# A change to a kernel

A Trainium2 kernel in Tile for eight cores. Each change is traced through the code before it is run; then its result is given, and at the end why.

## The inputs

From the reference program:

~~~python
kernel_name = 'mk_seq_preln_d1_jaxref_r4_938cf9'
~~~

The reference program's inputs, by name, type and shape, before any split over the cores:

~~~text
L0_attn_hidden_states: bfloat16 [8, 512, 512]
L0_attn_wq_a: bfloat16 [384, 512]
L0_attn_q_norm_w: bfloat16 [384]
L0_attn_wq_b: bfloat16 [3072, 384]
L0_attn_wkv_a: bfloat16 [192, 512]
L0_attn_kv_norm_w: bfloat16 [128]
L0_attn_wkv_b: bfloat16 [4096, 128]
L0_attn_wo: bfloat16 [512, 2048]
L0_ffn_gate_w: bfloat16 [512, 1536]
L0_ffn_up_w: bfloat16 [512, 1536]
L0_ffn_down_w: bfloat16 [1536, 512]
L0_ffn_gate_scale: bfloat16 [1536]
L0_ffn_up_scale: bfloat16 [1536]
L0_ffn_down_scale: bfloat16 [512]
~~~

## The kernel

This version passes the check below.

~~~python
import numpy as np
import ml_dtypes
from concourse import mybir
from concourse.masks import make_identity
ACT = mybir.ActivationFunctionType
ALU = mybir.AluOpType
AX = mybir.AxisListType
BF = mybir.dt.bfloat16
F32 = mybir.dt.float32
U16 = mybir.dt.uint16
ALL = ("core_a", "core_b", "hbm")
GROUPS = [list(range(8))]
SCALE = float(1.0 / np.sqrt(192.0))
def input_shard_spec():
    return {
        "L0_attn_hidden_states": (ALL, None, None),
        "L0_attn_wq_b": (ALL, None),
        "L0_attn_wkv_b": (ALL, None),
        "L0_attn_wo": (None, ALL),
        "L0_ffn_gate_w": (None, ALL),
        "L0_ffn_up_w": (None, ALL),
        "L0_ffn_down_w": (None, ALL),
        "L0_ffn_down_scale": (ALL,),
    }
def rope_tables():
    inv = 1.0 / 10000.0 ** (np.arange(0, 64, 2, dtype=np.float32) / 64)
    f = np.outer(np.arange(512, dtype=np.float32), inv).astype(np.float32)
    c, s = np.cos(f), np.sin(f)
    d = np.arange(128) % 64
    qc = c[:, d // 2].T
    qs = s[:, d // 2].T * np.where(d % 2 == 0, -1.0, 1.0)[:, None]
    qtab = np.stack([qc, qs], 1).astype(ml_dtypes.bfloat16)
    kc = c.reshape(4, 128, 32).transpose(1, 0, 2)
    ks = s.reshape(4, 128, 32).transpose(1, 0, 2)
    ktab = np.ascontiguousarray(np.stack([kc, ks], 1).astype(np.float32))
    return np.ascontiguousarray(qtab), ktab
def kernel(tc, ins, outs):
    nc = tc.nc
    V, S, G, T = nc.vector, nc.scalar, nc.gpsimd, nc.tensor
    ET = mybir.EngineType
    out = outs[0]
    xin = ins["L0_attn_hidden_states"]
    qtab_d, ktab_d = rope_tables()
    qtab_d = nc.inline_tensor(qtab_d, name="qtab_c")
    ktab_d = nc.inline_tensor(ktab_d, name="ktab_c")
    with (
        tc.sbuf_pool(name="w", bufs=1) as wp,
        tc.sbuf_pool(name="t", bufs=2) as tp,
        tc.sbuf_pool(name="big", bufs=1) as bp,
        tc.psum_pool(name="ps", bufs=1) as pp,
        tc.manual_schedule(engines={ET.PE, ET.Pool, ET.SP}),
    ):
        def psm(shape, dt, name):
            return pp.tile(shape, dt, name=name, tag="m", bufs=2)
        def pssc(shape, dt, name):
            return pp.tile(shape, dt, name=name, tag="sc", bufs=2)
        def psu(shape, dt, name):
            return pp.tile(shape, dt, name=name, tag="u", bufs=1)
        x = wp.tile([128, 4, 512], BF, name="x")
        wqb = wp.tile([128, 3, 384], BF, name="wqb")
        wkvb = wp.tile([128, 4, 128], BF, name="wkvb")
        wqa = bp.tile([128, 3, 512], BF, name="wqa", offset=16384 + 9216)
        wkva = bp.tile([128, 2, 512], BF, name="wkva", offset=16384 + 12288)
        vecs = wp.tile([30, 128], BF, name="vecs")
        wo = wp.tile([128, 4, 256], BF, name="wo")
        ktab = wp.tile([128, 2, 4, 32], F32, name="ktab")
        qtab = wp.tile([128, 2, 512], BF, name="qtab")
        wf = bp.tile([128, 2304], BF, name="wf", offset=16384)
        dsc = wp.tile([128, 64], BF, name="dsc")
        src = ins["L0_attn_wq_b"]
        kvn = ins["L0_attn_kv_norm_w"][:].rearrange("(a b) -> a b", b=128)
        for t in range(2):
            nc.sync.dma_start(out=x[:, t, :], in_=xin[0, t * 128:(t + 1) * 128, :])
        nc.scalar.dma_start(out=wqb[:, 0:2, :], in_=src[:, :].rearrange("(h p) c -> p h c", h=2)[0:128, :, :])
        nc.scalar.dma_start(out=wkvb[:], in_=ins["L0_attn_wkv_b"][:, :].rearrange("(j p) r -> p j r", p=128))
        nc.sync.dma_start(out=wqb[0:64, 2, :], in_=src[128:192, :])
        nc.sync.dma_start(out=wqb[64:128, 2, :], in_=src[320:384, :])
        nc.scalar.dma_start(out=vecs[0:3, :], in_=ins["L0_attn_q_norm_w"][:].rearrange("(a b) -> a b", b=128))
        nc.scalar.dma_start(out=vecs[3:4, :], in_=kvn)
        nc.scalar.dma_start(out=vecs[4:6, :].rearrange("a (b c) -> a b c", b=2), in_=kvn[0, :].rearrange("(a c) -> a c", a=2).unsqueeze(1).to_broadcast([2, 2, 64]))
        for t in range(2, 4):
            nc.sync.dma_start(out=x[:, t, :], in_=xin[0, t * 128:(t + 1) * 128, :])
        nc.sync.dma_start(out=wqa[:], in_=ins["L0_attn_wq_a"][:, :].rearrange("(t p) d -> p t d", p=128))
        nc.sync.dma_start(out=wkva[:, 0, :], in_=ins["L0_attn_wkv_a"][0:128, :])
        nc.sync.dma_start(out=wkva[0:64, 1, :], in_=ins["L0_attn_wkv_a"][128:192, :])
        nc.sync.dma_start(out=vecs[6:18, :], in_=ins["L0_ffn_gate_scale"][:].rearrange("(a b) -> a b", b=128))
        nc.sync.dma_start(out=vecs[18:30, :], in_=ins["L0_ffn_up_scale"][:].rearrange("(a b) -> a b", b=128))
        nc.sync.dma_start(out=ktab[:], in_=ktab_d[:, :, :, :])
        nc.sync.dma_start(out=wo[:], in_=ins["L0_attn_wo"][:, :].rearrange("(t p) d -> p t d", p=128))
        nc.sync.dma_start(out=qtab[:], in_=qtab_d[:, :, :])
        nc.sync.dma_start(out=dsc[:], in_=ins["L0_ffn_down_scale"][:].partition_broadcast(128))
        nc.sync.dma_start(out=wf[:, 0:768].rearrange("p (k i) -> p k i", k=4), in_=ins["L0_ffn_gate_w"][:, :].rearrange("(k p) i -> p k i", p=128))
        nc.sync.dma_start(out=wf[:, 768:1536].rearrange("p (k i) -> p k i", k=4), in_=ins["L0_ffn_up_w"][:, :].rearrange("(k p) i -> p k i", p=128))
        nc.sync.dma_start(out=wf[:, 1536:2304].rearrange("p (k i) -> p k i", k=12), in_=ins["L0_ffn_down_w"][:, :].rearrange("(k p) i -> p k i", p=128))
        ident = wp.tile([128, 128], BF, name="ident")
        make_identity(nc, ident[:])
        mhalf = wp.tile([128, 1], F32, name="mhalf")
        V.memset(mhalf[:], -0.5)
        WA = wp.tile([128, 8, 1152], BF, name="WA")
        WB = wp.tile([128, 8, 1024], BF, name="WB")
        WC = wp.tile([128, 36, 8, 64], BF, name="WC")
        WG = WC[:, 0:12, :, :].rearrange("p a b c -> p (a b c)").rearrange("p (k r i) -> p k r i", k=4, r=8)
        WU = WC[:, 12:24, :, :].rearrange("p a b c -> p (a b c)").rearrange("p (k r i) -> p k r i", k=4, r=8)
        WD = WC[:, 24:36, :, :]
        WGf = WG.rearrange("p k r i -> p k (r i)")
        WUf = WU.rearrange("p k r i -> p k (r i)")
        WDf = WD.rearrange("p k r i -> p k (r i)")
        def rsqrt(dst, src, mul, eps):
            V.tensor_scalar(dst, src, mul, eps, ALU.mult, ALU.add)
            G.tensor_tensor(dst, dst, mhalf[:].to_broadcast(list(dst.shape)), ALU.pow)
        def ln_tile(xsrc, xh, xT, mv, rs, t):
            st = tp.tile([128, 6], F32, name="bnst")
            V.bn_stats(st[:], xsrc[:, t, :])
            V.bn_aggr(mv[:, t, :], st[:])
            rsqrt(rs[:, t:t + 1], mv[:, t, 1:2], 1.0, 1e-5)
            V.tensor_scalar(xh[:, t, :], xsrc[:, t, :], mv[:, t, 0:1], rs[:, t:t + 1], ALU.subtract, ALU.mult)
        def ln_trans(xh, xT, t):
            ps = psm([128, 4, 128], BF, "xTp")
            for k in range(4):
                T.transpose(ps[:, k, :], xh[:, t, k * 128:(k + 1) * 128], ident[:])
            V.tensor_copy(xT[:, t, :, :], ps[:])
        xh = wp.tile([128, 4, 512], BF, name="xh")
        xT = wp.tile([128, 4, 4, 128], BF, name="xT")
        mv = wp.tile([128, 4, 2], F32, name="mv")
        rs = wp.tile([128, 4], F32, name="rs")
        ln_tile(x, xh, xT, mv, rs, 0)
        ln_tile(x, xh, xT, mv, rs, 1)
        vec = wp.tile([128, 30], F32, name="vec")
        qnw, kvnw, kvlo, kvhi = vec[:, 0:3], vec[:, 3:4], vec[:, 4:5], vec[:, 5:6]
        gsc, usc = vec[:, 6:18], vec[:, 18:30]
        vp = psm([128, 30], BF, "vp")
        T.transpose(vp[:], vecs[0:30, :], ident[0:30, 0:30])
        V.tensor_copy(vec[:], vp[:])
        payA = wp.tile([128, 3, 3, 128], BF, name="payA")
        qn_b = qnw.unsqueeze(1).unsqueeze(3)
        for h in range(2):
            ps = pssc([128, 3, 128], F32, "wqk")
            for c in range(3):
                T.matmul(ps[:, c, :], wqb[:, h, c * 128:(c + 1) * 128], wkvb[:, 2 * h, :], start=True, stop=True)
            V.tensor_tensor(payA[:, 0:2, :, h * 64:(h + 1) * 64], ps[:].rearrange("p c (s m) -> p s c m", s=2), qn_b.to_broadcast([128, 2, 3, 64]), ALU.mult)
        ps = psu([128, 3, 128], BF, "wpe")
        for c in range(3):
            T.transpose(ps[:, c, :], wqb[:, 2, c * 128:(c + 1) * 128], ident[:])
        V.tensor_tensor(payA[:, 2, :, :], ps[:], qnw.unsqueeze(2).to_broadcast([128, 3, 128]), ALU.mult)
        ln_tile(x, xh, xT, mv, rs, 2)
        ln_tile(x, xh, xT, mv, rs, 3)
        cc_cm = tc.collective(replica_groups=GROUPS, shared_outs=[WA[:], WB[:], WC[:]], sems=3)
        cc = cc_cm.__enter__()
        inc = cc.remote_dma_broadcast_einops(WA[:], payA[:].rearrange("p a b c -> p (a b c)"), remote_sem=cc.sems[0], repeat="R p f -> S p R f")
        cc.wait_inc(cc.sems[0], inc, acquire=[WA[:]])
        waT = wp.tile([128, 4, 576], BF, name="waT")
        for k in range(4):
            ps = psm([128, 576], BF, "waTp")
            ks = slice(k * 128, (k + 1) * 128)
            for t in range(3):
                T.transpose(ps[:, t * 128:(t + 1) * 128], wqa[:, t, ks], ident[:])
            T.transpose(ps[:, 384:512], wkva[:, 0, ks], ident[:])
            T.transpose(ps[:, 512:576], wkva[0:64, 1, ks], ident[0:64, 0:64])
            S.copy(waT[:, k, :], ps[:])
        qh = wp.tile([128, 4, 384], BF, name="qh")
        kvt = wp.tile([128, 4, 129], BF, name="kvt")
        G.memset(kvt[:, :, 128:129], 1.0)
        kpr = wp.tile([128, 4, 2, 64], BF, name="kpr")
        ss = wp.tile([128, 2, 4], F32, name="ss")
        qcT = wp.tile([128, 3, 4, 128], BF, name="qcT")
        psk = psu([128, 2, 512], F32, "psk")
        psqs = [pssc([128, 2, 512], F32, "psq%d" % i) for i in range(2)]
        def lora(t):
            psq = psqs[t // 2][:, t % 2, 0:384]
            pk = psk[:, t // 2, (t % 2) * 192:(t % 2) * 192 + 192]
            for k in range(4):
                T.matmul(psq, xT[:, t, k, :], waT[:, k, 0:384], start=(k == 0), stop=(k == 3))
            for k in range(4):
                T.matmul(pk, xT[:, t, k, :], waT[:, k, 384:576], start=(k == 0), stop=(k == 3))
            junk = tp.tile([128, 384], BF, name="junk")
            S.activation(junk[:], psq, ACT.Square, accum_out=ss[:, 0, t:t + 1], scale=float(384 ** -0.5))
            S.activation(junk[:, 0:128], pk[:, 0:128], ACT.Square, accum_out=ss[:, 1, t:t + 1], scale=float(128 ** -0.5))
            rsqrt(ss[:, :, t:t + 1], ss[:, :, t:t + 1], 1.0, 1e-6)
            V.tensor_scalar(qh[:, t, :], psq, ss[:, 0, t:t + 1], None, ALU.mult)
            V.tensor_scalar(kvt[:, t, 0:128], pk[:, 0:128], ss[:, 1, t:t + 1], None, ALU.mult)
        def lora_trans(t):
            ps = psm([128, 3, 128], BF, "qcTp")
            for c in range(3):
                T.transpose(ps[:, c, :], qh[:, t, c * 128:(c + 1) * 128], ident[:])
            S.copy(qcT[:, :, t, :], ps[:])
        ln_trans(xh, xT, 0)
        ln_trans(xh, xT, 1)
        lora(0)
        ln_trans(xh, xT, 2)
        lora(1)
        ln_trans(xh, xT, 3)
        lora(2)
        lora_trans(0)
        lora(3)
        lora_trans(1)
        lora_trans(2)
        kt = [wp.tile([128, 4, 32], F32, name="kt%d" % i) for i in range(4)]
        for a in range(2):
            sl = slice(2 * a, 2 * a + 2)
            kp = psk[:, a, 0:384].rearrange("p (t m) -> p t m", t=2)
            ev, od = kp[:, :, 128:192:2], kp[:, :, 129:192:2]
            V.tensor_tensor(kt[0][:, sl, :], ev, ktab[:, 0, sl, :], ALU.mult)
            V.tensor_tensor(kt[1][:, sl, :], od, ktab[:, 1, sl, :], ALU.mult)
            V.tensor_tensor(kt[2][:, sl, :], ev, ktab[:, 1, sl, :], ALU.mult)
            V.tensor_tensor(kt[3][:, sl, :], od, ktab[:, 0, sl, :], ALU.mult)
            for d in range(2):
                V.tensor_tensor(kpr[:, sl, d, 0:64:2], kt[0][:, sl, :], kt[1][:, sl, :], ALU.subtract)
                V.tensor_tensor(kpr[:, sl, d, 1:64:2], kt[2][:, sl, :], kt[3][:, sl, :], ALU.add)
        lora_trans(3)
        kdup = wp.tile([128, 4, 2, 2, 64], BF, name="kdup")
        for d in range(2):
            G.tensor_copy(kdup[:, :, :, d, :], kvt[:, :, 0:128].rearrange("p t (s m) -> p t s m", s=2))
        KT = wp.tile([128, 3, 512], BF, name="KT")
        for s_ in range(3):
            ps = psm([128, 512], BF, "KTp")
            for t in range(4):
                src_ = kpr[:, t, :, :] if s_ == 2 else kdup[:, t, s_, :, :]
                T.transpose(ps[:, t * 128:(t + 1) * 128], src_.rearrange("p a b -> p (a b)"), ident[:])
            if s_ == 2:
                V.tensor_copy(KT[:, 2, :], ps[:])
            else:
                V.tensor_scalar(KT[:, s_, :], ps[:], kvlo if s_ == 0 else kvhi, None, ALU.mult)
        qs = bp.tile([128, 8, 2, 512], BF, name="qs", offset=0)
        qp = wp.tile([128, 8, 512], BF, name="qp")
        UT = bp.tile([128, 16, 512], BF, name="UT", offset=16384)
        rinv = wp.tile([128, 16, 4], F32, name="rinv")
        WAv = WA[:].rearrange("p r (s c m) -> p r s c m", s=3, c=3)
        qcTf = qcT[:].rearrange("p c t m -> p c (t m)")
        swap = [i ^ 1 for i in range(32)]
        Ps = {}
        def QPpe(j):
            ps = psm([128, 512], F32, "qpp")
            for c in range(3):
                T.matmul(ps[:], WAv[:, j, 2, c, :], qcTf[:, c, :], start=(c == 0), stop=(c == 2))
            xb = tp.tile([128, 512], BF, name="xb")
            V.tensor_copy(xb[:], ps[:])
            xs = tp.tile([128, 512], BF, name="xs")
            V.stream_shuffle(xs[:], xb[:], swap)
            V.tensor_tensor(xb[:], xb[:], qtab[:, 0, :], ALU.mult)
            V.tensor_tensor(xs[:], xs[:], qtab[:, 1, :], ALU.mult)
            V.tensor_tensor(qp[:, j, :], xb[:], xs[:], ALU.add)
        def QPn(j, s_):
            ps = psm([128, 512], F32, "qnp")
            for c in range(3):
                T.matmul(ps[:], WAv[:, j, s_, c, :], qcTf[:, c, :], start=(c == 0), stop=(c == 2))
            S.copy(qs[:, j, s_, :], ps[:])
        def SC(j, kts):
            if j not in Ps:
                Ps[j] = tp.tile([128, 4, 2, 512], BF, name="P", bufs=2)
            for k in kts:
                ks = slice(k * 128, (k + 1) * 128)
                sc = pssc([128, 2, 512], F32, "sc")
                for i in range(3):
                    rhs = qp[:, j, :] if i == 2 else qs[:, j, i, :]
                    for a in range(2):
                        T.matmul(sc[:, a, :], KT[64 * a:64 * a + 64, i, ks], rhs[64 * a:64 * a + 64, :], start=(i == 0), stop=(i == 2))
                S.activation(Ps[j][:, k, :, :], sc[:], ACT.Exp, scale=SCALE)
        uns = {}
        def AV(j, a):
            h = 2 * j + a
            u = psu([128, 2, 512], F32, "u")
            for q in range(4):
                o = (q % 2) * 129
                for k in range(4):
                    T.matmul(u[:, q // 2, o:o + 129], Ps[j][:, k, a, q * 128:(q + 1) * 128], kvt[:, k, :], start=(k == 0), stop=(k == 3))
            uv = u[:, :, 0:258].rearrange("p a (b c) -> p a b c", b=2)
            rv = rinv[:, h, :].rearrange("p (a b) -> p a b", a=2)
            V.reciprocal(rv.unsqueeze(3), uv[:, :, :, 128:129])
            un = tp.tile([128, 2, 2, 128], BF, name="un")
            V.tensor_tensor(un[:], uv[:, :, :, 0:128], rv.unsqueeze(3).to_broadcast([128, 2, 2, 128]), ALU.mult)
            uns[h] = un
        def TR(j, a):
            h = 2 * j + a
            un = uns[h]
            ps = psm([128, 512], BF, "uTp")
            for q in range(4):
                T.transpose(ps[:, q * 128:(q + 1) * 128], un[:, q // 2, q % 2, :], ident[:])
            V.tensor_copy(UT[:, h, :], ps[:])
        x1 = wp.tile([128, 4, 512], F32, name="x1")
        ops = {}
        def OP(t, hs, fin=False):
            if t not in ops:
                ops[t] = psm([128, 512], F32, "op")
            for h in hs:
                T.matmul(ops[t][:], UT[:, h, t * 128:(t + 1) * 128], WB[:, h // 2, (h % 2) * 512:(h % 2 + 1) * 512], start=(h == 0), stop=(h == 15))
            if fin:
                V.tensor_tensor(x1[:, t, :], ops[t][:], x[:, t, :], ALU.add)
        payB = wp.tile([128, 2, 512], BF, name="payB")
        def PB(h):
            ps = psm([128, 512], BF, "wot")
            for t in range(4):
                T.transpose(ps[:, t * 128:(t + 1) * 128], wo[:, t, h * 128:(h + 1) * 128], ident[:])
            woT = tp.tile([128, 512], BF, name="woT")
            V.tensor_copy(woT[:], ps[:])
            ps2 = psm([128, 512], F32, "wov")
            T.matmul(ps2[:], wkvb[:, 2 * h + 1, :], woT[:], start=True, stop=True)
            V.tensor_scalar(payB[:, h, :], ps2[:], kvnw, None, ALU.mult)
        QPpe(0)
        QPn(0, 0)
        QPn(0, 1)
        SC(0, (0, 1))
        QPpe(1)
        PB(0)
        SC(0, (2, 3))
        PB(1)
        QPn(1, 0)
        QPn(1, 1)
        inc = cc.remote_dma_broadcast_einops(WB[:], payB[:].rearrange("p a b -> p (a b)"), remote_sem=cc.sems[1], repeat="R p f -> S p R f")
        cc.wait_inc(cc.sems[1], inc, acquire=[WB[:]])
        payC = wp.tile([128, 2304], BF, name="payC")
        we = bp.tile([128, 2304], U16, name="we", offset=16384 + 4608)
        wt = bp.tile([128, 2304], F32, name="wt", offset=32768)
        V.tensor_single_scalar(we[:], wf[:].bitcast(U16), 0x7F80, ALU.bitwise_and)
        wm = we[:].bitcast(BF)
        V.tensor_scalar(wm, wm, 2.0 ** -6, 1.5 * 2.0 ** 20, ALU.max, ALU.mult)
        G.tensor_tensor(wt[:], wf[:], wm, ALU.add)
        G.tensor_tensor(payC[:], wt[:], wm, ALU.subtract)
        dview = payC[:, 1536:2304].rearrange("p (k i) -> p k i", k=12)
        G.tensor_tensor(dview, dview, dsc[:].unsqueeze(1).to_broadcast([128, 12, 64]), ALU.mult)
        inc = cc.remote_dma_broadcast_einops(WG, payC[:, 0:768].rearrange("p (k i) -> p k i", k=4), remote_sem=cc.sems[2], repeat="R p k i -> S p k R i")
        inc += cc.remote_dma_broadcast_einops(WU, payC[:, 768:1536].rearrange("p (k i) -> p k i", k=4), remote_sem=cc.sems[2], repeat="R p k i -> S p k R i")
        inc += cc.remote_dma_broadcast_einops(WD, payC[:, 1536:2304].rearrange("p (k i) -> p k i", k=12), remote_sem=cc.sems[2], repeat="R p k i -> S p k R i")
        cc.wait_inc(cc.sems[2], inc, acquire=[WC[:]])
        cc_cm.__exit__(None, None, None)
        for j in range(1, 8):
            SC(j, (0, 1))
            if j >= 2:
                TR(j - 2, 1)
            if j < 7:
                QPpe(j + 1)
            AV(j - 1, 0)
            SC(j, (2, 3))
            TR(j - 1, 0)
            if j < 7:
                QPn(j + 1, 0)
            AV(j - 1, 1)
            if j < 7:
                QPn(j + 1, 1)
        OP(0, range(0, 10))
        TR(6, 1)
        AV(7, 0)
        OP(0, range(10, 13))
        AV(7, 1)
        TR(7, 0)
        OP(0, range(13, 15))
        TR(7, 1)
        OP(0, range(15, 16), True)
        x2 = wp.tile([128, 4, 512], BF, name="x2", tag="xh")
        x2T = wp.tile([128, 4, 4, 128], BF, name="x2T", tag="xT")
        mv2 = wp.tile([128, 4, 2], F32, name="mv2")
        rs2 = wp.tile([128, 4], F32, name="rs2")
        ln_tile(x1, x2, x2T, mv2, rs2, 0)
        OP(1, range(16), True)
        ln_tile(x1, x2, x2T, mv2, rs2, 1)
        OP(2, range(16), True)
        ln_tile(x1, x2, x2T, mv2, rs2, 2)
        ln_trans(x2, x2T, 0)
        ln_trans(x2, x2T, 1)
        OP(3, range(16), True)
        ln_tile(x1, x2, x2T, mv2, rs2, 3)
        F = bp.tile([128, 12, 512], BF, name="F", offset=32768)
        def GU(hf, ip):
            gu = pssc([128, 2, 2, 256], F32, "gu")
            for i2 in range(2):
                i = 2 * ip + i2
                is_ = slice(i * 128, (i + 1) * 128)
                for w_, W_ in enumerate((WGf, WUf)):
                    for k in range(4):
                        T.matmul(gu[:, i2, w_, :], W_[:, k, is_], x2T[:, 2 * hf:2 * hf + 2, k, :], start=(k == 0), stop=(k == 3))
                sg = tp.tile([128, 256], BF, name="sg")
                S.activation(sg[:], gu[:, i2, 0, :], ACT.Silu, scale=gsc[:, i:i + 1])
                V.scalar_tensor_tensor(F[:, i, hf * 256:(hf + 1) * 256], gu[:, i2, 1, :], usc[:, i:i + 1], sg[:], ALU.mult, ALU.mult)
        y = wp.tile([128, 4, 512], BF, name="y", tag="waT")
        def DN(t):
            ps = psm([128, 512], F32, "dn")
            for i in range(12):
                T.matmul(ps[:], F[:, i, t * 128:(t + 1) * 128], WDf[:, i, :], start=(i == 0), stop=(i == 11))
            V.tensor_tensor(y[:, t, :], ps[:], x1[:, t, :], ALU.add)
        for ip in range(6):
            GU(0, ip)
            if ip == 1:
                ln_trans(x2, x2T, 2)
                ln_trans(x2, x2T, 3)
        DN(0)
        DN(1)
        for ip in range(6):
            GU(1, ip)
        DN(2)
        DN(3)
        Y = bp.tile([128, 8, 2048], BF, name="Y", offset=0)
        with tc.collective(replica_groups=GROUPS, shared_outs=[Y[:]], sems=1) as cc:
            inc = cc.remote_dma_broadcast_einops(Y[:], y[:].rearrange("p t d -> p (t d)"), remote_sem=cc.sems[0], repeat="R p f -> S p R f")
            cc.wait_inc(cc.sems[0], inc, acquire=[Y[:]])
        for r in range(8):
            nc.sync.dma_start(out=out[r, :, :].rearrange("(t p) d -> p t d", p=128), in_=Y[:, r, :].rearrange("p (t d) -> p t d", t=4))
~~~

## The check

Each version is built for the chip and then run in the instruction-level simulator with its race detector on. The run must end, and the outputs must be finite and agree with the reference within bounds. A version can fail by a data race, a semaphore race, a deadlock, NaN or inf, wrong values, a read of memory that it has not written, or a refusal by the build. The simulator fills memory that was never written with NaN and refuses most reads of bytes that still belong to an earlier tile. Tile gives a tile its slot at its first write; tiles of one tag take their slots in the order in which the code first writes them, while other ready work may be reordered; a deadlock over slots is found when the kernel is built. The race detector takes semaphore waits and drains, with what follows from them, as order. Queue order serves between TensorE's matmuls and transposes, except in the row-tile case below; on another engine it does not order a compute instruction's write after an earlier compute instruction's read, whatever the distance. It also counts as data races, when nothing orders them, two engines on one PSUM bank and 32-partition quadrant, reads included; two matmuls from different row tiles of one tiling mode into one bank and quadrant; and two Pool instructions in which different Q7 cores both read or both write the same 16 partitions, the cores being counted from each operand's start partition. A wait on an engine's compute instruction covers its earlier compute instructions. Most reads of SBUF or PSUM bytes last written under another tensor's name are refused, padding included.

## Change 1, to the kernel above

~~~diff
--- before.py
+++ after.py
@@ -2,6 +2,7 @@
 import ml_dtypes
 from concourse import mybir
 from concourse.masks import make_identity
+from concourse.libnrt import PhysicalAddress, get_dma_mask_from_physical, logical_to_physical_core_id
 ACT = mybir.ActivationFunctionType
 ALU = mybir.AluOpType
 AX = mybir.AxisListType
@@ -30,8 +31,9 @@
     qc = c[:, d // 2].T
     qs = s[:, d // 2].T * np.where(d % 2 == 0, -1.0, 1.0)[:, None]
     qtab = np.stack([qc, qs], 1).astype(ml_dtypes.bfloat16)
-    kc = c.reshape(4, 128, 32).transpose(1, 0, 2)
-    ks = s.reshape(4, 128, 32).transpose(1, 0, 2)
+    d = np.arange(64)
+    kc = c[:, d // 2].reshape(4, 128, 64).transpose(1, 0, 2)
+    ks = (s[:, d // 2] * np.where(d % 2 == 0, -1.0, 1.0)).reshape(4, 128, 64).transpose(1, 0, 2)
     ktab = np.ascontiguousarray(np.stack([kc, ks], 1).astype(np.float32))
     return np.ascontiguousarray(qtab), ktab
 def kernel(tc, ins, outs):
@@ -48,54 +50,50 @@
         tc.sbuf_pool(name="t", bufs=2) as tp,
         tc.sbuf_pool(name="big", bufs=1) as bp,
         tc.psum_pool(name="ps", bufs=1) as pp,
-        tc.manual_schedule(engines={ET.PE, ET.Pool, ET.SP}),
+        tc.manual_schedule(),
     ):
-        def psm(shape, dt, name):
-            return pp.tile(shape, dt, name=name, tag="m", bufs=2)
-        def pssc(shape, dt, name):
-            return pp.tile(shape, dt, name=name, tag="sc", bufs=2)
-        def psu(shape, dt, name):
-            return pp.tile(shape, dt, name=name, tag="u", bufs=1)
+        uid = [0]
+        def PS(bank, shape, dt=F32):
+            uid[0] += 1
+            return pp.tile(shape, dt, name="ps%d" % uid[0], offset=bank * 2048)
         x = wp.tile([128, 4, 512], BF, name="x")
         wqb = wp.tile([128, 3, 384], BF, name="wqb")
         wkvb = wp.tile([128, 4, 128], BF, name="wkvb")
         wqa = bp.tile([128, 3, 512], BF, name="wqa", offset=16384 + 9216)
         wkva = bp.tile([128, 2, 512], BF, name="wkva", offset=16384 + 12288)
-        vecs = wp.tile([30, 128], BF, name="vecs")
+        vq = wp.tile([3, 128], BF, name="vq")
+        vkv = wp.tile([1, 3, 128], BF, name="vkv")
+        vs = wp.tile([24, 128], BF, name="vs")
         wo = wp.tile([128, 4, 256], BF, name="wo")
-        ktab = wp.tile([128, 2, 4, 32], F32, name="ktab")
+        ktab = wp.tile([128, 2, 4, 64], F32, name="ktab")
         qtab = wp.tile([128, 2, 512], BF, name="qtab")
         wf = bp.tile([128, 2304], BF, name="wf", offset=16384)
         dsc = wp.tile([128, 64], BF, name="dsc")
         src = ins["L0_attn_wq_b"]
-        kvn = ins["L0_attn_kv_norm_w"][:].rearrange("(a b) -> a b", b=128)
-        for t in range(2):
-            nc.sync.dma_start(out=x[:, t, :], in_=xin[0, t * 128:(t + 1) * 128, :])
-        nc.scalar.dma_start(out=wqb[:, 0:2, :], in_=src[:, :].rearrange("(h p) c -> p h c", h=2)[0:128, :, :])
-        nc.scalar.dma_start(out=wkvb[:], in_=ins["L0_attn_wkv_b"][:, :].rearrange("(j p) r -> p j r", p=128))
-        nc.sync.dma_start(out=wqb[0:64, 2, :], in_=src[128:192, :])
-        nc.sync.dma_start(out=wqb[64:128, 2, :], in_=src[320:384, :])
-        nc.scalar.dma_start(out=vecs[0:3, :], in_=ins["L0_attn_q_norm_w"][:].rearrange("(a b) -> a b", b=128))
-        nc.scalar.dma_start(out=vecs[3:4, :], in_=kvn)
-        nc.scalar.dma_start(out=vecs[4:6, :].rearrange("a (b c) -> a b c", b=2), in_=kvn[0, :].rearrange("(a c) -> a c", a=2).unsqueeze(1).to_broadcast([2, 2, 64]))
-        for t in range(2, 4):
-            nc.sync.dma_start(out=x[:, t, :], in_=xin[0, t * 128:(t + 1) * 128, :])
-        nc.sync.dma_start(out=wqa[:], in_=ins["L0_attn_wq_a"][:, :].rearrange("(t p) d -> p t d", p=128))
-        nc.sync.dma_start(out=wkva[:, 0, :], in_=ins["L0_attn_wkv_a"][0:128, :])
-        nc.sync.dma_start(out=wkva[0:64, 1, :], in_=ins["L0_attn_wkv_a"][128:192, :])
-        nc.sync.dma_start(out=vecs[6:18, :], in_=ins["L0_ffn_gate_scale"][:].rearrange("(a b) -> a b", b=128))
-        nc.sync.dma_start(out=vecs[18:30, :], in_=ins["L0_ffn_up_scale"][:].rearrange("(a b) -> a b", b=128))
-        nc.sync.dma_start(out=ktab[:], in_=ktab_d[:, :, :, :])
-        nc.sync.dma_start(out=wo[:], in_=ins["L0_attn_wo"][:, :].rearrange("(t p) d -> p t d", p=128))
-        nc.sync.dma_start(out=qtab[:], in_=qtab_d[:, :, :])
-        nc.sync.dma_start(out=dsc[:], in_=ins["L0_ffn_down_scale"][:].partition_broadcast(128))
-        nc.sync.dma_start(out=wf[:, 0:768].rearrange("p (k i) -> p k i", k=4), in_=ins["L0_ffn_gate_w"][:, :].rearrange("(k p) i -> p k i", p=128))
-        nc.sync.dma_start(out=wf[:, 768:1536].rearrange("p (k i) -> p k i", k=4), in_=ins["L0_ffn_up_w"][:, :].rearrange("(k p) i -> p k i", p=128))
-        nc.sync.dma_start(out=wf[:, 1536:2304].rearrange("p (k i) -> p k i", k=12), in_=ins["L0_ffn_down_w"][:, :].rearrange("(k p) i -> p k i", p=128))
         ident = wp.tile([128, 128], BF, name="ident")
         make_identity(nc, ident[:])
         mhalf = wp.tile([128, 1], F32, name="mhalf")
         V.memset(mhalf[:], -0.5)
+        for a in range(2):
+            nc.sync.dma_start(out=x[:, 2 * a:2 * a + 2, :], in_=xin[0, a * 256:(a + 1) * 256, :].rearrange("(t p) d -> p t d", p=128))
+        nc.scalar.dma_start(out=wkvb[:], in_=ins["L0_attn_wkv_b"][:, :].rearrange("(j p) r -> p j r", p=128))
+        nc.scalar.dma_start(out=wqb[:, 0:2, :], in_=src[:, :].rearrange("(h p) c -> p h c", h=2)[0:128, :, :])
+        nc.sync.dma_start(out=wqb[0:64, 2, :], in_=src[128:192, :])
+        nc.sync.dma_start(out=wqb[64:128, 2, :], in_=src[320:384, :])
+        nc.sync.dma_start(out=wqa[:], in_=ins["L0_attn_wq_a"][:, :].rearrange("(t p) d -> p t d", p=128))
+        nc.sync.dma_start(out=wkva[:, 0, :], in_=ins["L0_attn_wkv_a"][0:128, :])
+        nc.sync.dma_start(out=wkva[0:64, 1, :], in_=ins["L0_attn_wkv_a"][128:192, :])
+        nc.sync.dma_start(out=vq[:], in_=ins["L0_attn_q_norm_w"][:].rearrange("(a b) -> a b", b=128))
+        nc.sync.dma_start(out=vkv[:, 0, :], in_=ins["L0_attn_kv_norm_w"][:].rearrange("(a b) -> a b", b=128))
+        nc.sync.dma_start(out=ktab[:], in_=ktab_d[:, :, :, :])
+        nc.sync.dma_start(out=qtab[:], in_=qtab_d[:, :, :])
+        nc.sync.dma_start(out=wo[:], in_=ins["L0_attn_wo"][:, :].rearrange("(t p) d -> p t d", p=128))
+        nc.sync.dma_start(out=wf[:, 0:768].rearrange("p (k i) -> p k i", k=4), in_=ins["L0_ffn_gate_w"][:, :].rearrange("(k p) i -> p k i", p=128))
+        nc.sync.dma_start(out=wf[:, 768:1536].rearrange("p (k i) -> p k i", k=4), in_=ins["L0_ffn_up_w"][:, :].rearrange("(k p) i -> p k i", p=128))
+        nc.sync.dma_start(out=wf[:, 1536:2304].rearrange("p (k i) -> p k i", k=12), in_=ins["L0_ffn_down_w"][:, :].rearrange("(k p) i -> p k i", p=128))
+        nc.sync.dma_start(out=dsc[:], in_=ins["L0_ffn_down_scale"][:].partition_broadcast(128))
+        nc.sync.dma_start(out=vs[0:12, :], in_=ins["L0_ffn_gate_scale"][:].rearrange("(a b) -> a b", b=128))
+        nc.sync.dma_start(out=vs[12:24, :], in_=ins["L0_ffn_up_scale"][:].rearrange("(a b) -> a b", b=128))
         WA = wp.tile([128, 8, 1152], BF, name="WA")
         WB = wp.tile([128, 8, 1024], BF, name="WB")
         WC = wp.tile([128, 36, 8, 64], BF, name="WC")
@@ -105,121 +103,136 @@
         WGf = WG.rearrange("p k r i -> p k (r i)")
         WUf = WU.rearrange("p k r i -> p k (r i)")
         WDf = WD.rearrange("p k r i -> p k (r i)")
-        def rsqrt(dst, src, mul, eps):
-            V.tensor_scalar(dst, src, mul, eps, ALU.mult, ALU.add)
-            G.tensor_tensor(dst, dst, mhalf[:].to_broadcast(list(dst.shape)), ALU.pow)
-        def ln_tile(xsrc, xh, xT, mv, rs, t):
-            st = tp.tile([128, 6], F32, name="bnst")
-            V.bn_stats(st[:], xsrc[:, t, :])
-            V.bn_aggr(mv[:, t, :], st[:])
-            rsqrt(rs[:, t:t + 1], mv[:, t, 1:2], 1.0, 1e-5)
+        def ln_stats(xsrc, mv, rs, ts):
+            sts = []
+            for t in ts:
+                st = tp.tile([128, 6], F32, name="bnst")
+                V.bn_stats(st[:], xsrc[:, t, :])
+                sts.append(st)
+            for t, st in zip(ts, sts):
+                V.bn_aggr(mv[:, t, :], st[:])
+            a, b = ts[0], ts[-1] + 1
+            V.tensor_scalar(rs[:, a:b], mv[:, a:b, 1], 1e-5, None, ALU.add)
+            G.tensor_tensor(rs[:, a:b], rs[:, a:b], mhalf[:].to_broadcast([128, b - a]), ALU.pow)
+        def ln_apply(xsrc, xh, mv, rs, t):
             V.tensor_scalar(xh[:, t, :], xsrc[:, t, :], mv[:, t, 0:1], rs[:, t:t + 1], ALU.subtract, ALU.mult)
-        def ln_trans(xh, xT, t):
-            ps = psm([128, 4, 128], BF, "xTp")
+        def ln_trans(xh, xT, t, bank, eng):
+            ps = PS(bank, [128, 4, 128], BF)
             for k in range(4):
                 T.transpose(ps[:, k, :], xh[:, t, k * 128:(k + 1) * 128], ident[:])
-            V.tensor_copy(xT[:, t, :, :], ps[:])
+            if eng is V:
+                V.tensor_copy(xT[:, t, :, :], ps[:])
+            else:
+                S.copy(xT[:, t, :, :], ps[:])
+        wrm = PS(7, [128, 128])
+        for i in range(24):
+            T.matmul(wrm[:], ident[:], ident[:], start=True, stop=True)
         xh = wp.tile([128, 4, 512], BF, name="xh")
         xT = wp.tile([128, 4, 4, 128], BF, name="xT")
         mv = wp.tile([128, 4, 2], F32, name="mv")
         rs = wp.tile([128, 4], F32, name="rs")
-        ln_tile(x, xh, xT, mv, rs, 0)
-        ln_tile(x, xh, xT, mv, rs, 1)
-        vec = wp.tile([128, 30], F32, name="vec")
-        qnw, kvnw, kvlo, kvhi = vec[:, 0:3], vec[:, 3:4], vec[:, 4:5], vec[:, 5:6]
-        gsc, usc = vec[:, 6:18], vec[:, 18:30]
-        vp = psm([128, 30], BF, "vp")
-        T.transpose(vp[:], vecs[0:30, :], ident[0:30, 0:30])
-        V.tensor_copy(vec[:], vp[:])
+        ln_stats(x, mv, rs, (0, 1))
+        ln_stats(x, mv, rs, (2, 3))
+        for t in range(4):
+            ln_apply(x, xh, mv, rs, t)
         payA = wp.tile([128, 3, 3, 128], BF, name="payA")
-        qn_b = qnw.unsqueeze(1).unsqueeze(3)
         for h in range(2):
-            ps = pssc([128, 3, 128], F32, "wqk")
+            ps = PS(h, [128, 3, 128])
             for c in range(3):
                 T.matmul(ps[:, c, :], wqb[:, h, c * 128:(c + 1) * 128], wkvb[:, 2 * h, :], start=True, stop=True)
-            V.tensor_tensor(payA[:, 0:2, :, h * 64:(h + 1) * 64], ps[:].rearrange("p c (s m) -> p s c m", s=2), qn_b.to_broadcast([128, 2, 3, 64]), ALU.mult)
-        ps = psu([128, 3, 128], BF, "wpe")
+            S.copy(payA[:, 0:2, :, h * 64:(h + 1) * 64], ps[:].rearrange("p c (s m) -> p s c m", s=2))
+        ps = PS(2, [128, 3, 128], BF)
         for c in range(3):
             T.transpose(ps[:, c, :], wqb[:, 2, c * 128:(c + 1) * 128], ident[:])
-        V.tensor_tensor(payA[:, 2, :, :], ps[:], qnw.unsqueeze(2).to_broadcast([128, 3, 128]), ALU.mult)
-        ln_tile(x, xh, xT, mv, rs, 2)
-        ln_tile(x, xh, xT, mv, rs, 3)
+        S.copy(payA[:, 2, :, :], ps[:])
         cc_cm = tc.collective(replica_groups=GROUPS, shared_outs=[WA[:], WB[:], WC[:]], sems=3)
         cc = cc_cm.__enter__()
         inc = cc.remote_dma_broadcast_einops(WA[:], payA[:].rearrange("p a b c -> p (a b c)"), remote_sem=cc.sems[0], repeat="R p f -> S p R f")
         cc.wait_inc(cc.sems[0], inc, acquire=[WA[:]])
         waT = wp.tile([128, 4, 576], BF, name="waT")
         for k in range(4):
-            ps = psm([128, 576], BF, "waTp")
+            ps = PS(4 + k, [128, 576], BF)
             ks = slice(k * 128, (k + 1) * 128)
             for t in range(3):
                 T.transpose(ps[:, t * 128:(t + 1) * 128], wqa[:, t, ks], ident[:])
             T.transpose(ps[:, 384:512], wkva[:, 0, ks], ident[:])
             T.transpose(ps[:, 512:576], wkva[0:64, 1, ks], ident[0:64, 0:64])
             S.copy(waT[:, k, :], ps[:])
+        for t in range(4):
+            ln_trans(xh, xT, t, t, V)
         qh = wp.tile([128, 4, 384], BF, name="qh")
         kvt = wp.tile([128, 4, 129], BF, name="kvt")
-        G.memset(kvt[:, :, 128:129], 1.0)
+        V.memset(kvt[:, :, 128:129], 1.0)
         kpr = wp.tile([128, 4, 2, 64], BF, name="kpr")
-        ss = wp.tile([128, 2, 4], F32, name="ss")
+        ss = wp.tile([128, 4, 2], F32, name="ss")
         qcT = wp.tile([128, 3, 4, 128], BF, name="qcT")
-        psk = psu([128, 2, 512], F32, "psk")
-        psqs = [pssc([128, 2, 512], F32, "psq%d" % i) for i in range(2)]
+        pqs, pks = {}, {}
         def lora(t):
-            psq = psqs[t // 2][:, t % 2, 0:384]
-            pk = psk[:, t // 2, (t % 2) * 192:(t % 2) * 192 + 192]
+            psq = pqs[t] = PS(t, [128, 384])
+            psk = pks[t] = PS(4 + t, [128, 192])
             for k in range(4):
-                T.matmul(psq, xT[:, t, k, :], waT[:, k, 0:384], start=(k == 0), stop=(k == 3))
+                T.matmul(psk[:], xT[:, t, k, :], waT[:, k, 384:576], start=(k == 0), stop=(k == 3))
             for k in range(4):
-                T.matmul(pk, xT[:, t, k, :], waT[:, k, 384:576], start=(k == 0), stop=(k == 3))
+                T.matmul(psq[:], xT[:, t, k, :], waT[:, k, 0:384], start=(k == 0), stop=(k == 3))
             junk = tp.tile([128, 384], BF, name="junk")
-            S.activation(junk[:], psq, ACT.Square, accum_out=ss[:, 0, t:t + 1], scale=float(384 ** -0.5))
-            S.activation(junk[:, 0:128], pk[:, 0:128], ACT.Square, accum_out=ss[:, 1, t:t + 1], scale=float(128 ** -0.5))
-            rsqrt(ss[:, :, t:t + 1], ss[:, :, t:t + 1], 1.0, 1e-6)
-            V.tensor_scalar(qh[:, t, :], psq, ss[:, 0, t:t + 1], None, ALU.mult)
-            V.tensor_scalar(kvt[:, t, 0:128], pk[:, 0:128], ss[:, 1, t:t + 1], None, ALU.mult)
+            S.activation(junk[:, 0:128], psk[:, 0:128], ACT.Square, accum_out=ss[:, t, 1:2], scale=float(128 ** -0.5))
+            S.activation(junk[:], psq[:], ACT.Square, accum_out=ss[:, t, 0:1], scale=float(384 ** -0.5))
+            V.tensor_scalar(ss[:, t, :], ss[:, t, :], 1e-6, None, ALU.add)
+            G.tensor_tensor(ss[:, t, :], ss[:, t, :], mhalf[:].to_broadcast([128, 2]), ALU.pow)
+        def krope(t):
+            kp = pks[t][:, 128:192]
+            kc = tp.tile([128, 64], F32, name="kc")
+            ksn = tp.tile([128, 64], F32, name="ksn")
+            V.tensor_tensor(kc[:], kp, ktab[:, 0, t, :], ALU.mult)
+            V.tensor_tensor(ksn[:, 0:64:2], kp[:, 1:64:2], ktab[:, 1, t, 0:64:2], ALU.mult)
+            V.tensor_tensor(ksn[:, 1:64:2], kp[:, 0:64:2], ktab[:, 1, t, 1:64:2], ALU.mult)
+            V.tensor_tensor(kpr[:, t, :, :], kc[:].unsqueeze(1).to_broadcast([128, 2, 64]), ksn[:].unsqueeze(1).to_broadcast([128, 2, 64]), ALU.add)
+        def lora_scale(t):
+            S.activation(qh[:, t, :], pqs[t][:], ACT.Copy, scale=ss[:, t, 0:1])
+            V.tensor_scalar(kvt[:, t, 0:128], pks[t][:, 0:128], ss[:, t, 1:2], None, ALU.mult)
         def lora_trans(t):
-            ps = psm([128, 3, 128], BF, "qcTp")
+            ps = PS(t, [128, 3, 128], BF)
             for c in range(3):
                 T.transpose(ps[:, c, :], qh[:, t, c * 128:(c + 1) * 128], ident[:])
-            S.copy(qcT[:, :, t, :], ps[:])
-        ln_trans(xh, xT, 0)
-        ln_trans(xh, xT, 1)
+            V.tensor_tensor(qcT[:, :, t, :], ps[:], qnw.unsqueeze(2).to_broadcast([128, 3, 128]), ALU.mult)
+        KT = wp.tile([128, 3, 512], BF, name="KT")
+        def keys(s_, bank):
+            ps = PS(bank, [128, 512], BF)
+            for t in range(4):
+                src_ = kpr[:, t, :, :] if s_ == 2 else kvt[:, t, 64 * s_:64 * s_ + 64].unsqueeze(1).to_broadcast([128, 2, 64])
+                T.transpose(ps[:, t * 128:(t + 1) * 128], src_, ident[:])
+            if s_ == 2:
+                S.copy(KT[:, 2, :], ps[:])
+            else:
+                V.tensor_scalar(KT[:, s_, :], ps[:], vec[:, 4 + s_:5 + s_], None, ALU.mult)
+        vec = wp.tile([128, 6], F32, name="vec")
+        qnw, kvnw = vec[:, 0:3], vec[:, 3:4]
+        vp = PS(3, [128, 12], BF)
         lora(0)
-        ln_trans(xh, xT, 2)
+        krope(0)
         lora(1)
-        ln_trans(xh, xT, 3)
+        V.tensor_copy(vkv[0:1, 1:3, :].rearrange("o s (d m) -> o s d m", d=2), vkv[0:1, 0, :].rearrange("o (s m) -> o s m", s=2).unsqueeze(2).to_broadcast([1, 2, 2, 64]))
+        lora_scale(0)
+        krope(1)
+        T.transpose(vp[:, 0:3], vq[:], ident[0:3, 0:3])
+        for i in range(3):
+            T.transpose(vp[:, 6 + 2 * i:7 + 2 * i], vkv[0:1, i, :], ident[0:1, 0:1])
+        V.tensor_copy(vec[:, 0:3], vp[:, 0:3])
+        V.tensor_copy(vec[:, 3:6], vp[:, 6:12:2])
         lora(2)
+        lora_scale(1)
         lora_trans(0)
+        krope(2)
         lora(3)
         lora_trans(1)
+        lora_scale(2)
+        krope(3)
         lora_trans(2)
-        kt = [wp.tile([128, 4, 32], F32, name="kt%d" % i) for i in range(4)]
-        for a in range(2):
-            sl = slice(2 * a, 2 * a + 2)
-            kp = psk[:, a, 0:384].rearrange("p (t m) -> p t m", t=2)
-            ev, od = kp[:, :, 128:192:2], kp[:, :, 129:192:2]
-            V.tensor_tensor(kt[0][:, sl, :], ev, ktab[:, 0, sl, :], ALU.mult)
-            V.tensor_tensor(kt[1][:, sl, :], od, ktab[:, 1, sl, :], ALU.mult)
-            V.tensor_tensor(kt[2][:, sl, :], ev, ktab[:, 1, sl, :], ALU.mult)
-            V.tensor_tensor(kt[3][:, sl, :], od, ktab[:, 0, sl, :], ALU.mult)
-            for d in range(2):
-                V.tensor_tensor(kpr[:, sl, d, 0:64:2], kt[0][:, sl, :], kt[1][:, sl, :], ALU.subtract)
-                V.tensor_tensor(kpr[:, sl, d, 1:64:2], kt[2][:, sl, :], kt[3][:, sl, :], ALU.add)
+        lora_scale(3)
+        keys(2, 4)
         lora_trans(3)
-        kdup = wp.tile([128, 4, 2, 2, 64], BF, name="kdup")
-        for d in range(2):
-            G.tensor_copy(kdup[:, :, :, d, :], kvt[:, :, 0:128].rearrange("p t (s m) -> p t s m", s=2))
-        KT = wp.tile([128, 3, 512], BF, name="KT")
-        for s_ in range(3):
-            ps = psm([128, 512], BF, "KTp")
-            for t in range(4):
-                src_ = kpr[:, t, :, :] if s_ == 2 else kdup[:, t, s_, :, :]
-                T.transpose(ps[:, t * 128:(t + 1) * 128], src_.rearrange("p a b -> p (a b)"), ident[:])
-            if s_ == 2:
-                V.tensor_copy(KT[:, 2, :], ps[:])
-            else:
-                V.tensor_scalar(KT[:, s_, :], ps[:], kvlo if s_ == 0 else kvhi, None, ALU.mult)
+        keys(0, 5)
+        keys(1, 6)
         qs = bp.tile([128, 8, 2, 512], BF, name="qs", offset=0)
         qp = wp.tile([128, 8, 512], BF, name="qp")
         UT = bp.tile([128, 16, 512], BF, name="UT", offset=16384)
@@ -227,9 +240,13 @@
         WAv = WA[:].rearrange("p r (s c m) -> p r s c m", s=3, c=3)
         qcTf = qcT[:].rearrange("p c t m -> p c (t m)")
         swap = [i ^ 1 for i in range(32)]
-        Ps = {}
+        Ps, uns, scb = {}, {}, [0]
+        mb = [0]
+        def mbank():
+            mb[0] ^= 1
+            return 6 + mb[0]
         def QPpe(j):
-            ps = psm([128, 512], F32, "qpp")
+            ps = PS(mbank(), [128, 512])
             for c in range(3):
                 T.matmul(ps[:], WAv[:, j, 2, c, :], qcTf[:, c, :], start=(c == 0), stop=(c == 2))
             xb = tp.tile([128, 512], BF, name="xb")
@@ -240,7 +257,7 @@
             V.tensor_tensor(xs[:], xs[:], qtab[:, 1, :], ALU.mult)
             V.tensor_tensor(qp[:, j, :], xb[:], xs[:], ALU.add)
         def QPn(j, s_):
-            ps = psm([128, 512], F32, "qnp")
+            ps = PS(mbank(), [128, 512])
             for c in range(3):
                 T.matmul(ps[:], WAv[:, j, s_, c, :], qcTf[:, c, :], start=(c == 0), stop=(c == 2))
             S.copy(qs[:, j, s_, :], ps[:])
@@ -249,16 +266,16 @@
                 Ps[j] = tp.tile([128, 4, 2, 512], BF, name="P", bufs=2)
             for k in kts:
                 ks = slice(k * 128, (k + 1) * 128)
-                sc = pssc([128, 2, 512], F32, "sc")
+                sc = PS(2 * (scb[0] % 2), [128, 2, 512])
+                scb[0] += 1
                 for i in range(3):
                     rhs = qp[:, j, :] if i == 2 else qs[:, j, i, :]
                     for a in range(2):
                         T.matmul(sc[:, a, :], KT[64 * a:64 * a + 64, i, ks], rhs[64 * a:64 * a + 64, :], start=(i == 0), stop=(i == 2))
                 S.activation(Ps[j][:, k, :, :], sc[:], ACT.Exp, scale=SCALE)
-        uns = {}
-        def AV(j, a):
+        def AV(j, a, bank=4):
             h = 2 * j + a
-            u = psu([128, 2, 512], F32, "u")
+            u = PS(bank, [128, 2, 512])
             for q in range(4):
                 o = (q % 2) * 129
                 for k in range(4):
@@ -269,49 +286,54 @@
             un = tp.tile([128, 2, 2, 128], BF, name="un")
             V.tensor_tensor(un[:], uv[:, :, :, 0:128], rv.unsqueeze(3).to_broadcast([128, 2, 2, 128]), ALU.mult)
             uns[h] = un
-        def TR(j, a):
+        def TR(j, a, bank=None):
             h = 2 * j + a
             un = uns[h]
-            ps = psm([128, 512], BF, "uTp")
+            ps = PS(mbank() if bank is None else bank, [128, 512], BF)
             for q in range(4):
                 T.transpose(ps[:, q * 128:(q + 1) * 128], un[:, q // 2, q % 2, :], ident[:])
             V.tensor_copy(UT[:, h, :], ps[:])
         x1 = wp.tile([128, 4, 512], F32, name="x1")
         ops = {}
-        def OP(t, hs, fin=False):
+        def OP(t, hs, bank=None):
             if t not in ops:
-                ops[t] = psm([128, 512], F32, "op")
+                ops[t] = PS(bank, [128, 512])
             for h in hs:
                 T.matmul(ops[t][:], UT[:, h, t * 128:(t + 1) * 128], WB[:, h // 2, (h % 2) * 512:(h % 2 + 1) * 512], start=(h == 0), stop=(h == 15))
-            if fin:
-                V.tensor_tensor(x1[:, t, :], ops[t][:], x[:, t, :], ALU.add)
+        def OPfin(t):
+            V.tensor_tensor(x1[:, t, :], ops[t][:], x[:, t, :], ALU.add)
         payB = wp.tile([128, 2, 512], BF, name="payB")
-        def PB(h):
-            ps = psm([128, 512], BF, "wot")
+        woT = [wp.tile([128, 512], BF, name="woT%d" % h) for h in range(2)]
+        def PB1(h, bank):
+            ps = PS(bank, [128, 512], BF)
             for t in range(4):
                 T.transpose(ps[:, t * 128:(t + 1) * 128], wo[:, t, h * 128:(h + 1) * 128], ident[:])
-            woT = tp.tile([128, 512], BF, name="woT")
-            V.tensor_copy(woT[:], ps[:])
-            ps2 = psm([128, 512], F32, "wov")
-            T.matmul(ps2[:], wkvb[:, 2 * h + 1, :], woT[:], start=True, stop=True)
+            V.tensor_copy(woT[h][:], ps[:])
+        def PB2(h, bank):
+            ps2 = PS(bank, [128, 512])
+            T.matmul(ps2[:], wkvb[:, 2 * h + 1, :], woT[h][:], start=True, stop=True)
             V.tensor_scalar(payB[:, h, :], ps2[:], kvnw, None, ALU.mult)
+        payC = wp.tile([128, 2304], BF, name="payC")
+        we = bp.tile([128, 2304], U16, name="we", offset=16384 + 4608)
+        wt = bp.tile([128, 2304], F32, name="wt", offset=32768)
+        wm = we[:].bitcast(BF)
+        fv = wp.tile([128, 24], F32, name="fv")
+        gsc, usc = fv[:, 0:12], fv[:, 12:24]
+        PB1(0, 0)
+        PB1(1, 1)
         QPpe(0)
         QPn(0, 0)
         QPn(0, 1)
+        PB2(0, 4)
+        PB2(1, 5)
+        inc = cc.remote_dma_broadcast_einops(WB[:], payB[:].rearrange("p a b -> p (a b)"), remote_sem=cc.sems[1], repeat="R p f -> S p R f")
+        cc.wait_inc(cc.sems[1], inc, acquire=[WB[:]])
         SC(0, (0, 1))
         QPpe(1)
-        PB(0)
         SC(0, (2, 3))
-        PB(1)
         QPn(1, 0)
         QPn(1, 1)
-        inc = cc.remote_dma_broadcast_einops(WB[:], payB[:].rearrange("p a b -> p (a b)"), remote_sem=cc.sems[1], repeat="R p f -> S p R f")
-        cc.wait_inc(cc.sems[1], inc, acquire=[WB[:]])
-        payC = wp.tile([128, 2304], BF, name="payC")
-        we = bp.tile([128, 2304], U16, name="we", offset=16384 + 4608)
-        wt = bp.tile([128, 2304], F32, name="wt", offset=32768)
         V.tensor_single_scalar(we[:], wf[:].bitcast(U16), 0x7F80, ALU.bitwise_and)
-        wm = we[:].bitcast(BF)
         V.tensor_scalar(wm, wm, 2.0 ** -6, 1.5 * 2.0 ** 20, ALU.max, ALU.mult)
         G.tensor_tensor(wt[:], wf[:], wm, ALU.add)
         G.tensor_tensor(payC[:], wt[:], wm, ALU.subtract)
@@ -336,55 +358,68 @@
             AV(j - 1, 1)
             if j < 7:
                 QPn(j + 1, 1)
-        OP(0, range(0, 10))
-        TR(6, 1)
-        AV(7, 0)
-        OP(0, range(10, 13))
-        AV(7, 1)
-        TR(7, 0)
-        OP(0, range(13, 15))
-        TR(7, 1)
-        OP(0, range(15, 16), True)
+            if j == 4:
+                fp = PS(mbank(), [128, 24], BF)
+                T.transpose(fp[:], vs[:], ident[0:24, 0:24])
+                V.tensor_copy(fv[:], fp[:])
+        OP(0, range(0, 12), 6)
+        TR(6, 1, 7)
+        AV(7, 0, 4)
+        AV(7, 1, 0)
+        OP(0, range(12, 14))
+        OP(1, range(0, 14), 2)
+        TR(7, 0, 7)
+        TR(7, 1, 3)
+        OP(0, range(14, 16))
+        OPfin(0)
+        OP(1, range(14, 16))
+        OPfin(1)
         x2 = wp.tile([128, 4, 512], BF, name="x2", tag="xh")
         x2T = wp.tile([128, 4, 4, 128], BF, name="x2T", tag="xT")
         mv2 = wp.tile([128, 4, 2], F32, name="mv2")
         rs2 = wp.tile([128, 4], F32, name="rs2")
-        ln_tile(x1, x2, x2T, mv2, rs2, 0)
-        OP(1, range(16), True)
-        ln_tile(x1, x2, x2T, mv2, rs2, 1)
-        OP(2, range(16), True)
-        ln_tile(x1, x2, x2T, mv2, rs2, 2)
-        ln_trans(x2, x2T, 0)
-        ln_trans(x2, x2T, 1)
-        OP(3, range(16), True)
-        ln_tile(x1, x2, x2T, mv2, rs2, 3)
+        ln_stats(x1, mv2, rs2, (0, 1))
+        ln_apply(x1, x2, mv2, rs2, 0)
+        ln_apply(x1, x2, mv2, rs2, 1)
+        OP(2, range(16), 4)
+        OPfin(2)
+        OP(3, range(0, 8), 5)
+        ln_trans(x2, x2T, 0, 6, S)
+        ln_trans(x2, x2T, 1, 7, S)
+        OP(3, range(8, 16))
+        OPfin(3)
+        ln_stats(x1, mv2, rs2, (2, 3))
+        ln_apply(x1, x2, mv2, rs2, 2)
+        ln_apply(x1, x2, mv2, rs2, 3)
         F = bp.tile([128, 12, 512], BF, name="F", offset=32768)
-        def GU(hf, ip):
-            gu = pssc([128, 2, 2, 256], F32, "gu")
-            for i2 in range(2):
-                i = 2 * ip + i2
-                is_ = slice(i * 128, (i + 1) * 128)
-                for w_, W_ in enumerate((WGf, WUf)):
-                    for k in range(4):
-                        T.matmul(gu[:, i2, w_, :], W_[:, k, is_], x2T[:, 2 * hf:2 * hf + 2, k, :], start=(k == 0), stop=(k == 3))
-                sg = tp.tile([128, 256], BF, name="sg")
-                S.activation(sg[:], gu[:, i2, 0, :], ACT.Silu, scale=gsc[:, i:i + 1])
-                V.scalar_tensor_tensor(F[:, i, hf * 256:(hf + 1) * 256], gu[:, i2, 1, :], usc[:, i:i + 1], sg[:], ALU.mult, ALU.mult)
+        gb = [0]
+        def GU(hf, i):
+            gu = PS(gb[0] % 6, [128, 2, 256])
+            gb[0] += 1
+            is_ = slice(i * 128, (i + 1) * 128)
+            for w_, W_ in enumerate((WGf, WUf)):
+                for k in range(4):
+                    T.matmul(gu[:, w_, :], W_[:, k, is_], x2T[:, 2 * hf:2 * hf + 2, k, :], start=(k == 0), stop=(k == 3))
+            sg = tp.tile([128, 256], BF, name="sg", bufs=4)
+            S.activation(sg[:], gu[:, 0, :], ACT.Silu, scale=gsc[:, i:i + 1])
+            V.scalar_tensor_tensor(F[:, i, hf * 256:(hf + 1) * 256], gu[:, 1, :], usc[:, i:i + 1], sg[:], ALU.mult, ALU.mult)
         y = wp.tile([128, 4, 512], BF, name="y", tag="waT")
         def DN(t):
-            ps = psm([128, 512], F32, "dn")
+            ps = PS(6 + t % 2, [128, 512])
             for i in range(12):
                 T.matmul(ps[:], F[:, i, t * 128:(t + 1) * 128], WDf[:, i, :], start=(i == 0), stop=(i == 11))
             V.tensor_tensor(y[:, t, :], ps[:], x1[:, t, :], ALU.add)
-        for ip in range(6):
-            GU(0, ip)
-            if ip == 1:
-                ln_trans(x2, x2T, 2)
-                ln_trans(x2, x2T, 3)
+        for i in range(12):
+            GU(0, i)
+            if i == 3:
+                ln_trans(x2, x2T, 2, 6, S)
+                ln_trans(x2, x2T, 3, 7, S)
+        GU(1, 0)
+        GU(1, 1)
         DN(0)
         DN(1)
-        for ip in range(6):
-            GU(1, ip)
+        for i in range(2, 12):
+            GU(1, i)
         DN(2)
         DN(3)
         Y = bp.tile([128, 8, 2048], BF, name="Y", offset=0)
~~~

### Trace

1. Hunks in diff order.
- Import: three unused names from `concourse.libnrt`.
- `rope_tables`: `ktab` becomes [128,2,4,64], with a sign in the sine.
- Setup: `tc.manual_schedule()` for every engine; `PS(bank, ...)` replaces the PSUM tags m, sc and u; `vecs` splits into `vq`, `vkv` and `vs`; DMAs are reordered.
- Front: `ln_stats`/`ln_apply`; 24 warm-up matmuls in bank 7; the q norm leaves `payA`; `krope`, `lora_scale` and `keys` are new; `kdup` and `kt` go.
- Attention: explicit banks, `mbank()` giving 7, 6, 7, ...; `PB` splits; the WB broadcast moves ahead of `SC(0)`.
- Tail: `fv` filled at j == 4; `OP` banks 6, 2, 4, 5; `GU` one bank each, modulo 6; `sg` bufs 4; DN banks 6 and 7.

2. Rope table. Does the signed form equal the old one? `ksn[:, 0:64:2]` is odd times -sin and `ksn[:, 1:64:2]` is even times sin; `kc` is kp times cos. Even output is ev·cos − od·sin, odd is od·cos + ev·sin. These match. The stack is [128,2,4,64], the tile's shape, and `astype(np.float32)` removes the float64 of `np.where`.

3. SBUF space. The total is near 208 KiB, so the change is counted in bytes per partition.
- Removed or old: `vecs` 256, `ktab` 1024, `vec` 128, `kt` 2048, `kdup` 2048, `woT` 2x1024, `sg` 2x512. Sum 8576.
- New: `vq` 256, `vkv` 768, `vs` 256, `ktab` 2048, `vec` 32, `fv` 96, `woT` 2048, `sg` 4x512, `kc` and `ksn` 2x256 each. Sum 8576.
The footprint is unchanged, so it fits where the earlier kernel fit.

4. Norm vectors. `vp` is bank 3, 12 bf16 columns. `T.transpose(vp[:, 0:3], vq[:], ...)` has an odd count, and the three one-column transposes start at columns 6, 8 and 10. Does a partner slot damage a value? The Trainium skill's PSUM page says a 2-byte transpose writes whole 4-byte words, and a last element without a partner zeroes the other half. The first zeroes column 3; the others start at bytes 12, 16 and 20, word-aligned, and zero columns 7, 9 and 11. The reads are `vp[:, 0:3]` and `vp[:, 6:12:2]`, so only columns 0, 1, 2, 6, 8, 10. All written, none overwritten.
`vkv` rows 1 and 2 are written by the V copy from row 0 before the transposes. They hold half s of the norm twice, so `vec[:, 4 + s_]` equals the old `kvlo`/`kvhi`, and `vec[:, 3:4]` is `kvnw`.

5. q norm moved. `payA` had its partition = q-rank index within chunk c, and `qcT[p, c, t, :]` has the same index. Scaling `qcT` by `qnw[p, c]` gives the same contraction. `vec` is filled before `lora_trans(0)` in program order. Values agree up to bf16 rounding.

6. PSUM live ranges in the front part. With all engines in program order, a fault needs a tile whose first write comes before the last access of an older tile in that bank.
- Bank 7: `wrm`, then `waT` k=3, then `pks[3]`; `wrm` is never read, and the PE writes keep queue order.
- Bank 3: `ln_trans` 3 (V copy), `vp` (copied before `lora(2)`), `pqs[3]`, then `lora_trans(3)` after `lora_scale(3)`.
- Bank 0: h=0 of `payA`, `ln_trans` 0, `pqs[0]` last read by `lora_scale(0)`, then `lora_trans(0)`. Bank 1: `lora_scale(1)` precedes `lora_trans(1)`. Bank 2: `lora_scale(2)` precedes `lora_trans(2)`.
- `keys(2, 4)`, `keys(0, 5)`, `keys(1, 6)` follow the last `krope` and `lora_scale` of tokens 0, 1 and 2.
No crossing.

7. Two engines on one bank. `pks[t]` is read by ACT (Square) and by V (`krope`, `lora_scale`), and `gu` by ACT and V. Is there a collision? Each pair is within one tile, where same-bank accesses of two engines are serialized, and different tiles at one offset are parted by the release, which depends on all accessors. That closes the reads too.

8. Attention banks. `SC` alternates banks 0-1 and 2-3; `AV` takes 4-5; `mbank` 6 and 7. Row tiles a=0 and a=1 of `SC` go to `sc[:, 0, :]` and `sc[:, 1, :]`, each a full 2 KiB bank, so never one bank. First trip: PB1 in 0 and 1, QPpe(0) in 7, QPn in 6 and 7, PB2 in 4 and 5, all copied before reuse. At j=4, `fp` takes the next `mbank` and is copied at once. At j=7 the last `AV(6, 1)` leaves `un` live for h=13 only, since `TR(6, 0)` went before it.

9. Tail. `OP(0, range(0, 12), 6)` reads UT heads 0 to 11; `TR(5, 1)` at j=7 wrote head 11. `TR(6, 1, 7)` writes 13 before `OP(0, range(12, 14))`. `AV(7, 0, 4)` and `AV(7, 1, 0)` hold two `un` slots, 13 already transposed. Bank 6 keeps the open group until `OPfin(0)`; nothing else takes it. `OP(1)` in 2 and `TR(7, 1, 3)` in 3 are disjoint, so no start flag clears the other's bits. `OP(2)` 4 and `OP(3)` 5 follow the reads of u; `ln_trans` in 6 and 7 follow `OPfin(0)` and `TR(7, 0, 7)`.

10. GU and DN. The two groups in one bank are sequential: w_=0 ends before w_=1 starts, and clearing bits leaves data, by the PSUM page of the Trainium skill. `GU` cycles banks 0 to 5, `ln_trans` at i == 3 uses 6 and 7, DN 6 and 7 later. `DN(0)` reads F columns 0-127 of all 12 blocks, written by the twelve `GU(0, i)`. Moving `GU(1, 0)` and `GU(1, 1)` ahead needs x2T tokens 2 and 3, transposed at i == 3.

11. Waits across cores. Can Pool, if it holds `wait_inc`, block what its peers need? `payA` now needs only PE and ACT plus loads and `ident`. `payB` needs `lora`'s pow, which stands before the WB wait, and `PB2`, also before it. The payC work on Pool follows the WB wait, and `UT`'s first write on V waits for payC's reads of `wf` without Pool needing V's later work. No cycle. Which engine carries the wait is not printed, but program order is a valid order for every placement.

12. Operand legality. `S.activation(qh..., ACT.Copy, scale=ss[:, t, 0:1])` uses a per-partition scale, which the ScalarE page allows. Pool touches only `rs` and `ss` in SBUF. `keys` hands `T.transpose` a [128,2,64] operand with a zero step, or a 3-D `kpr` slice, where the old code flattened. Dim 0 gives the partitions and later dims are element steps, so the engine can read 128 columns; any shape check of the builder on this is not printed.

13. Weighing. No certain fault appears. The riskiest new accesses are the bank reuses, closed by the release of the older tile and by live ranges that never cross in program order, such as `lora_scale(t)` before `lora_trans(t)`. The remaining doubt is a builder refusal of the unflattened `src_`. Forecast: it passes.

Verdict before the run: it passes the check (chance of passing: 77 in 100).

### Result

The version was refused by the build.

~~~text
AssertionError: matmul: the stationary operand (lhsT) lowers to [[516, 128], [0, 2], [1, 64]], which must be a [K, M] pattern with exactly one free dimension (got 3 dims including the partition dim); slice or rearrange lhsT so its free dims merge (the compiler back end: "RHS AP can only have one free dimension")
~~~

## Trying a fix

The message refuses a stationary operand whose two free dims do not merge. Its partition step 516 is 4 x 129, the row of `kvt`, so the line is `src_` in `keys` for `s_` 0 or 1. There `unsqueeze(1).to_broadcast([128, 2, 64])` gives step 0 over 2 copies and step 1 over 64, and no flattening can join those. `keys(2, 4)` comes first and was not refused: in `kpr` the halves lie 64 apart and merge. Change 1 set this off by dropping `kdup`. Step 12 noticed the operand but left it as a doubt. The repair tried here supplies stored duplicates. A separate 2048-byte `kdup` could overrun the nearly full SBUF, so it borrows the `xh` slot, idle between the last `ln_trans` of `xh` and the first write of `x2`.

~~~diff
--- before.py
+++ after.py
@@ -197,9 +197,12 @@
             V.tensor_tensor(qcT[:, :, t, :], ps[:], qnw.unsqueeze(2).to_broadcast([128, 3, 128]), ALU.mult)
         KT = wp.tile([128, 3, 512], BF, name="KT")
+        kdup = wp.tile([128, 2, 4, 2, 64], BF, name="kdup", tag="xh")
         def keys(s_, bank):
             ps = PS(bank, [128, 512], BF)
+            if s_ < 2:
+                V.tensor_copy(kdup[:, s_, :, :, :], kvt[:, :, 64 * s_:64 * s_ + 64].unsqueeze(2).to_broadcast([128, 4, 2, 64]))
             for t in range(4):
-                src_ = kpr[:, t, :, :] if s_ == 2 else kvt[:, t, 64 * s_:64 * s_ + 64].unsqueeze(1).to_broadcast([128, 2, 64])
-                T.transpose(ps[:, t * 128:(t + 1) * 128], src_, ident[:])
+                src_ = kpr[:, t, :, :] if s_ == 2 else kdup[:, s_, t, :, :]
+                T.transpose(ps[:, t * 128:(t + 1) * 128], src_.rearrange("p a b -> p (a b)"), ident[:])
             if s_ == 2:
                 S.copy(KT[:, 2, :], ps[:])
~~~

Each half of `kdup` for one token is 128 adjacent elements, so the flattened operand has one free dim. The 2048 bytes fit in the 4096-byte slot of `xh`, whose last reader precedes the copies in program order, and `x2` is written long after; the footprint stays the same. Vector copies both halves after `lora_scale(3)`, without a cycle. The code after `keys` was never built, so a hidden fault in the attention or tail banks remains the main risk. Chance of passing: 78 in 100.

The patched version passed the check.

The run confirms that stored duplicates satisfy the build and that the rest of the changed kernel passes; the patched version was not run on a chip. The patch cures the fault for the check. It gives up the removal of `kdup`: its two copies return, now on Vector instead of Pool, and the transposes of `keys(0, 5)` and `keys(1, 6)` wait for them. The flattening of the `kpr` slice was not tested alone, so it is not proven necessary.

## Why change 1 failed

The rule that decides the case comes from the build's own message: a stationary operand is a [K, M] pattern with exactly one free dimension once it is lowered. In a PE transpose the data is that operand, so the rule reaches every `src_` in `keys`. Before the change, `kdup` held each half twice in adjacent elements and the call flattened `src_` with `rearrange("p a b -> p (a b)")`, which left one run of 128 elements.

On a chip. The build refuses this version, so no program exists and nothing reaches a chip.

The trace in hindsight. Step 12 met the deciding line but drew too much from a rule about partitions. It said "Dim 0 gives the partitions and later dims are element steps, so the engine can read 128 columns" and left the shape check open as not printed. That SBUF rule settles which partitions an operand covers, not how many free dims a stationary operand may have. The step also treated the zero-step operand and the contiguous `kpr` slice as one case; only the first cannot merge.

The diff gave the warning: it deletes `kdup` and its two `G.tensor_copy` calls, whose sole purpose was to store each half twice. Step 13 named the unflattened `src_` as the remaining doubt but ranked the bank reuses as riskier; the patched version passed with those reuses untouched.

Step 12 is also too narrow where it says that Pool touches only `rs` and `ss` in SBUF: Pool also reads `mhalf`, `wf`, `wm` and `dsc` and writes `wt` and `payC`. These too are SBUF tiles, so this did not decide the result.

Step 11 left open which engine carries the wait: `cc.wait_inc` by default executes nothing and holds no engine; later accesses to the acquired buffers wait.

To carry over. For any view given as the stationary operand of a matmul (outside DoubleRow) or PE transpose, such as a broadcast view in place of a stored duplicate, write out its step and count pairs and check that the free dims merge into one.
